# A change to a kernel

A Trainium2 kernel in raw Bass. Each change is traced through the code before it is run; then its result is given, and at the end why.

## The inputs

The reference program's inputs, by name, type and shape:

~~~text
dense_ctx: float32 [2048, 16]
ids: int32 [2048, 39]
tbl_0: float32 [12500, 16]
tbl_1: float32 [12500, 16]
tbl_2: float32 [12500, 16]
tbl_3: float32 [1250, 16]
tbl_4: float32 [1000, 16]
tbl_5: float32 [1000, 16]
tbl_6: float32 [125000, 16]
tbl_7: float32 [1000, 16]
tbl_8: float32 [125000, 16]
tbl_9: float32 [125000, 16]
tbl_10: float32 [125000, 16]
tbl_11: float32 [12500, 16]
tbl_12: float32 [1250, 16]
tbl_13: float32 [12500, 16]
tbl_14: float32 [1000, 16]
tbl_15: float32 [1250, 16]
tbl_16: float32 [1250, 16]
tbl_17: float32 [1250, 16]
tbl_18: float32 [125000, 16]
tbl_19: float32 [12500, 16]
tbl_20: float32 [1000, 16]
tbl_21: float32 [125000, 16]
tbl_22: float32 [125000, 16]
tbl_23: float32 [1250, 16]
tbl_24: float32 [125000, 16]
tbl_25: float32 [1000, 16]
tbl_26: float32 [1000, 16]
tbl_27: float32 [12500, 16]
tbl_28: float32 [1000, 16]
tbl_29: float32 [1000, 16]
tbl_30: float32 [12500, 16]
tbl_31: float32 [125000, 16]
tbl_32: float32 [1000, 16]
tbl_33: float32 [1250, 16]
tbl_34: float32 [1000, 16]
tbl_35: float32 [1000, 16]
tbl_36: float32 [1000, 16]
tbl_37: float32 [125000, 16]
tbl_38: float32 [1000, 16]
W_top1: float32 [272, 512]
b_top1: float32 [512]
W_top2: float32 [512, 256]
b_top2: float32 [256]
W_top3: float32 [256, 1]
L0_rec_W0: float32 [1521, 128]
L0_rec_W1: float32 [2496, 128]
L0_rec_W2: float32 [2496, 128]
L0_rec_b0: float32 [128]
L0_rec_b1: float32 [128]
L0_rec_b2: float32 [128]
~~~

## The kernel

This version passes the check below. Lines that stand in the diff are not repeated here, as marked.

~~~python
from contextlib import ExitStack
# ... lines 2 to 7 stand in the diff
AX = mybir.AxisListType
FIELDS, DIM, BATCH = 39, 16, 2048
P = 128
HALF = 64
TILE = 512
BLOCKS = BATCH // P
D_PER_TILE = TILE // P
TILES = DIM // D_PER_TILE
COLS = BATCH * DIM
SHIFTS = FIELDS // 2 + 1
PAIR_CHUNKS = 7
# ... lines 19 to 31 stand in the diff
            return ctx.enter_context(nc.sbuf_tensor(name, shape, dt))
        def sem(name):
            return ctx.enter_context(nc.semaphore(name))
        ident = sb("ident", [P, P])
        ids = sb("ids_block", [P, FIELDS], U32)
        rows = sb("embedding_rows", [P, FIELDS * DIM])
        x_out = sb("x_out", [FIELDS, 2, TILE])
# ... lines 39 to 71 stand in the diff
        top1_bank = bank[3:7]
        top2_bank = bank[0:2]
        y_bank = bank[7]
        x_rows = nc.dram_tensor("x_rows", [X_ROWS, COLS], F32, kind="Internal").ap()
        ident_zero = sem("ident_zero")
# ... lines 77 to 85 stand in the diff
        gathered = sem("rows_gathered")
        transposed = sem("x_transposed")
        x_copied = sem("x_copied")
# ... lines 89 to 104 stand in the diff
        top2_out = sem("top2_out")
        y_made = sem("y_made")
        y_copied = sem("y_copied")
        y_stored = sem("y_stored")
        block = ctx.enter_context(nc.Block())
        def over_blocks(eng, body):
            body(0)
            with eng.Fori(1, LAST) as b:
                body(b)
            body(LAST)
        def last(b):
            return isinstance(b, int) and b == LAST
        def first(b):
            return isinstance(b, int) and b == 0
# ... lines 119 to 124 stand in the diff
            pool.wait_ge(ident_zero, 1)
            pool.affine_select(out=ident[:, :], in_=ident[:, :], compare_op=ALU.not_equal, fill=1.0,
                               base=0, pattern=[[-1, P]], channel_multiplier=1).then_inc(ident_ready, 1)
            def gather(b):
                if not first(b):
                    pool.wait_ge(gathered, b * (FIELDS * 16))
                pool.dma_start(ids[:, :], t["ids"][bass.ds(b * P, P), :]).then_inc(ids_loaded, 16)
                pool.wait_ge(ids_loaded, b * 16 + 16)
                if not first(b):
                    pool.wait_ge(transposed, b * TILES)
                pool.sem_inc(ids_in_place, 1)
                for f in range(FIELDS):
                    pool.indirect_dma_start(
                        out=rows[:, f * DIM:(f + 1) * DIM], out_offset=None, in_=t["tbl"][f],
                        in_offset=bass.IndirectOffsetOnAxis(ap=ids[:, f:f + 1], axis=0),
                    ).then_inc(gathered, 16)
# ... lines 141 to 163 stand in the diff
                for odd in range(2):
                    sp.dma_start(x_wide[odd * HALF:(odd + 1) * HALF, j % 2, :, :],
                                 x_window(odd, 2, WIDE_CHUNKS, 0, col, lead=HALF)
# ... lines 167 to 253 stand in the diff
        def _(pe):
            def transposes(b, j):
                n = b * TILES + j
                if not (first(b) and j < 2):
                    pe.wait_ge(x_copied, n - 1)
                    pe.sem_inc(x_bank_free, 1)
                bank_ = x_bank[j % 2]
                by_d = rows[:, :].rearrange("p (f d) -> p d f", d=DIM)
                for k in range(D_PER_TILE):
# ... lines 263 to 290 stand in the diff
                        pe.wait_ge(gathered, b * (FIELDS * 16) + 2 * FIELDS * 16)
                    if j >= TILES // 2 and not last(b):
                        transposes(b + 1, 2 * j - TILES)
# ... lines 294 to 312 stand in the diff
            def top_layers23(q):
                pe.wait_ge(top1_out, 4 * q + 4)
                if q:
                    pe.wait_ge(top2_out, 2 * q)
                for m in range(TOP2 // P):
                    for k in range(TOP1 // P):
                        ins = nc.tensor.matmul(top2_bank[m][:, :], wt2[:, k, m * P:(m + 1) * P],
                                               act1[:, q % 2, k, :], start=(k == 0), stop=(k == TOP1 // P - 1))
                    ins.then_inc(top2_made, 1)
                pe.wait_ge(top2_out, 2 * q + 2)
                if q:
                    pe.wait_ge(y_copied, q)
                for k in range(TOP2 // P):
# ... lines 326 to 334 stand in the diff
            for q in range(groups):
                if q + 1 < groups:
                    top_layer1(q + 1)
# ... lines 338 to 344 stand in the diff
                if j >= 2:
                    act.wait_ge(x_stored[j - 2], b * 32 + 32)
                elif not first(b):
                    act.wait_ge(x_stored[j + 2], b * 32)
                nc.scalar.activation(x_out[:, j % 2, :], x_bank[j % 2][0:FIELDS, :], ACT.Copy).then_inc(x_copied, 1)
                act.wait_ge(x_copied, n + 1)
                col = b * (P * DIM) + j * TILE
# ... lines 352 to 385 stand in the diff
                    if q >= 2 and m == 0:
                        act.wait_ge(top2_made, 2 * (q - 1))
# ... lines 388 to 394 stand in the diff
                    finish_top1(q + 1)
                for m in range(TOP2 // P):
                    act.wait_ge(top2_made, 2 * q + m + 1)
                    if q and m == 0:
                        act.wait_ge(y_made, q)
                    nc.scalar.activation(act2[:, m, :], top2_bank[m][:, :], ACT.Relu,
                                         bias=bt2[:, m:m + 1]).then_inc(top2_out, 1)
                act.wait_ge(y_made, q + 1)
                nc.scalar.activation(y_row[:, q * TILE:(q + 1) * TILE], y_bank[0:1, :], ACT.Copy).then_inc(y_copied, 1)
def kernel(**inputs):
    import numpy as np
    import concourse.bacc as bacc
# ... lines 407 to 413 stand in the diff
        "ids": given["ids"],
        "dense": np.ascontiguousarray(given["dense_ctx"].T),
        "W0": W0[(f * FIELDS + partner).ravel()].reshape(shape),
        "W0_mirror": W0[(partner * FIELDS + f).ravel()].reshape(shape),
        "W1": given["L0_rec_W1"], "W2": given["L0_rec_W2"],
        "b0": given["L0_rec_b0"], "b1": given["L0_rec_b1"], "b2": given["L0_rec_b2"],
        "Wt1": given["W_top1"], "bt1": given["b_top1"], "Wt2": given["W_top2"], "bt2": given["b_top2"],
        "Wt3": given["W_top3"],
    }
    for i in range(FIELDS):
        arrays[f"tbl_{i}"] = given[f"tbl_{i}"]
    nc = bacc.Bacc("TRN2", target_bir_lowering=False, num_devices=1)
    t = {n: nc.dram_tensor(f"in_{n}", a.shape, mybir.dt.from_np(a.dtype), kind="ExternalInput").ap()
         for n, a in arrays.items()}
    t["ids"] = t["ids"].bitcast(U32)
    t["tbl"] = [t[f"tbl_{i}"] for i in range(FIELDS)]
    t["out"] = nc.dram_tensor("out_y", (BATCH, 1), F32, kind="ExternalOutput").ap()
    build(nc, t)
    r = run_bass_kernel_spmd(nc, [{f"in_{n}": a for n, a in arrays.items()}], core_ids=[0])
    return r.results[0]["out_y"]
~~~

## The check

Each version is built for the chip and then run in the instruction-level simulator with its race detector on. The run must end, and the outputs must be finite and agree with the reference within bounds. A version can fail by a data race, a semaphore race, a deadlock, NaN or inf, wrong values, a read of memory that it has not written, or a refusal by the build. The simulator fills memory that was never written with NaN and refuses most reads of bytes that still belong to an earlier tile.

## Change 1, to the kernel above

~~~diff
--- before.py
+++ after.py
@@ -2,6 +2,7 @@
 import concourse.bass as bass
 from concourse import mybir
 F32 = mybir.dt.float32
+F32R = mybir.dt.float32r
 U32 = mybir.dt.uint32
 ALU = mybir.AluOpType
 ACT = mybir.ActivationFunctionType
@@ -19,13 +20,34 @@
 PAIR_GROUPS = 3
 PAIR_ROWS = PAIR_GROUPS * FIELDS
 WIDE_CHUNKS = (FIELDS + 1) // 2
-X_ROWS = FIELDS + SHIFTS - 1
-WIDE_RING = 8
-PAIR_RING = 4
+X_ROWS = FIELDS + PAIR_GROUPS * PAIR_CHUNKS - 1
+UNIT = 2
+CHUNKS = (PAIR_CHUNKS, WIDE_CHUNKS, WIDE_CHUNKS)
+SPLIT = ((1,), (1, 4, 7), (1, 3, 5, 7))
+FULL_RING = 4
+SPLIT_RING = 2
 TOP1, TOP2, DENSE = 512, 256, 16
 LAST = BLOCKS - 1
 def pair_rows(c):
-    return PAIR_ROWS if c else 2 * FIELDS
+    return PAIR_ROWS if c < PAIR_CHUNKS - 1 else 2 * FIELDS
+def shift(c, g):
+    return 3 * c + (1, 0, 2)[g]
+def units(layer):
+    return [(u, u * UNIT, min(u * UNIT + UNIT, CHUNKS[layer])) for u in range(-(-CHUNKS[layer] // UNIT))]
+def is_split(layer, u):
+    return u in SPLIT[layer]
+def units_before(layer, u, split):
+    order = [(l, v) for l in (1, 0, 2) for v, _, _ in units(l)]
+    return sum(is_split(*x) == split for x in order[:order.index((layer, u))])
+def weight_slot(layer, c):
+    kind = is_split(layer, c // UNIT)
+    return sum(is_split(layer, k // UNIT) == kind for k in range(c))
+PER_TILE = {k: sum(is_split(l, u) == k for l in range(3) for u, _, _ in units(l)) for k in (False, True)}
+AHEAD = {k: sum(is_split(0, u) == k for u, _, _ in units(0)) for k in (False, True)}
+SPLIT_CHUNKS = [sum(is_split(l, c // UNIT) for c in range(CHUNKS[l])) for l in range(3)]
+FINISH2_AT, FINISH0_AT = 1, 1
+assert len(SPLIT[1]) > FINISH2_AT and len(SPLIT[2]) > FINISH0_AT
+assert TILES * PER_TILE[False] % FULL_RING == 0 and TILES * PER_TILE[True] % SPLIT_RING == 0
 def build(nc, t):
     with ExitStack() as ctx:
         def sb(name, shape, dt=F32):
@@ -39,33 +61,43 @@
         x_base = sb("x_base", [PAIR_ROWS, TILE])
         x_pairs = sb("x_pairs", [PAIR_ROWS, PAIR_CHUNKS, TILE])
         x_wide = sb("x_wide", [P, 2, WIDE_CHUNKS, TILE])
-        pair_z = sb("pair_products", [PAIR_ROWS, PAIR_RING, TILE])
-        wide_z = sb("wide_products", [P, WIDE_RING, TILE])
+        z_full = sb("z_full", [P, FULL_RING, UNIT, TILE])
+        z_split = sb("z_split", [P, SPLIT_RING, UNIT, TILE])
+        z_hi = sb("z_hi", [P, SPLIT_RING, UNIT, TILE], F32R)
+        z_lo = sb("z_lo", [P, SPLIT_RING, UNIT, TILE], F32R)
         h1 = sb("h1_twice", [P, TILE])
         h2 = sb("h2_twice", [P, TILE])
-        w0 = sb("w0", [PAIR_ROWS, PAIR_CHUNKS, P])
-        w0_mirror = sb("w0_mirror", [PAIR_ROWS, PAIR_CHUNKS, P])
-        w1 = sb("w1", [P, WIDE_CHUNKS, P])
-        w2 = sb("w2", [P, WIDE_CHUNKS, P])
+        w_full = [sb(f"w{l}_full", [P, CHUNKS[l] - SPLIT_CHUNKS[l], P]) for l in range(3)]
+        w_hi = [sb(f"w{l}_hi", [P, SPLIT_CHUNKS[l], P], F32R) for l in range(3)]
+        w_lo = [sb(f"w{l}_lo", [P, SPLIT_CHUNKS[l], P], F32R) for l in range(3)]
         b0 = sb("b0", [P, 1])
         b1 = sb("b1", [P, 1])
         b2 = sb("b2", [P, 1])
-        wt1 = sb("wt1", [P, 2, TOP1])
-        wt1_dense = sb("wt1_dense", [DENSE, TOP1])
-        wt2 = sb("wt2", [P, TOP1 // P, TOP2])
-        wt3 = sb("wt3", [P, TOP2 // P])
         bt1 = sb("bt1", [P, TOP1 // P])
         bt2 = sb("bt2", [P, TOP2 // P])
+        wt3 = sb("wt3", [P, TOP2 // P])
         direct01 = sb("direct01", [P, 2, TILE])
         direct2 = sb("direct2", [P, TILE])
-        part01 = sb("part01", [P, TILES, P])
-        part2 = sb("part2", [P, TILES, P])
+        part01 = sb("part01", [P, P])
+        part2 = sb("part2", [P, P])
         tower01 = sb("tower01", [P, BATCH])
         tower2 = sb("tower2", [P, BATCH])
-        dense = x_pairs[0:DENSE, 0:BATCH // TILE, :].rearrange("p a n -> p (a n)")
-        act1 = x_wide[:, 0, 0:2 * TOP1 // P, :].rearrange("p (s m) n -> p s m n", s=2)
-        act2 = x_wide[:, 0, 8:8 + TOP2 // P, :]
-        y_row = x_wide[0:1, 0, 12:16, :].rearrange("p a n -> p (a n)")
+        stage = x_wide[:, 1, :, :].rearrange("p c n -> p (c n)")
+        at = 0
+        w_raw = []
+        for l in range(3):
+            w_raw.append(stage[:, at:at + CHUNKS[l] * P].rearrange("p (c s) -> p c s", s=P))
+            at += CHUNKS[l] * P
+        w0_mirror = stage[:, at:at + PAIR_CHUNKS * P].rearrange("p (c s) -> p c s", s=P)
+        late = x_pairs[:, :, :].rearrange("p c n -> p (c n)")
+        wt1_dense = late[0:DENSE, 0:TOP1]
+        free = x_wide[:, 0, :, :].rearrange("p c n -> p (c n)")
+        wt1 = free[:, 0:2 * TOP1].rearrange("p (k s) -> p k s", k=2)
+        wt2 = free[:, 2 * TOP1:4 * TOP1].rearrange("p (k s) -> p k s", k=TOP1 // P)
+        dense = late[0:DENSE, TOP1:TOP1 + BATCH]
+        act1 = x_wide[:, 0, 4:12, :].rearrange("p (s m) n -> p s m n", s=2)
+        act2 = x_wide[:, 0, 12:12 + TOP2 // P, :]
+        y_row = x_wide[0:1, 0, 14:18, :].rearrange("p a n -> p (a n)")
         bank = [ctx.enter_context(nc.psum_tensor(f"bank{i}", [P, TILE], F32)) for i in range(8)]
         acc0, acc1, acc2 = bank[0:3]
         x_bank = bank[3:5]
@@ -77,9 +109,11 @@
         ident_ready = sem("ident_ready")
         cin_weights = sem("cin_weights_loaded")
         top_weights = sem("top_weights_loaded")
-        dense_loaded = sem("dense_loaded")
-        w0_ready = sem("w0_ready")
-        pad_ready = sem("pad_ready")
+        biases_loaded = sem("biases_loaded")
+        pad_zero = sem("pad_zero")
+        w0_added = sem("w0_added")
+        w_hi_made = sem("w_hi_made")
+        weights_ready = sem("weights_ready")
         ids_loaded = sem("ids_loaded")
         ids_in_place = sem("ids_in_place")
         x_bank_free = sem("x_bank_free")
@@ -89,16 +123,17 @@
         x_stored = [sem(f"x_stored{i}") for i in range(TILES)]
         pairs_loaded = sem("x_pairs_loaded")
         wide_loaded = [sem(f"x_wide_loaded{i}") for i in range(2)]
-        pair_made = sem("pair_products_made")
-        pair_used = sem("pair_products_used")
-        wide_made = sem("wide_products_made")
-        wide_used = sem("wide_products_used")
+        full_made = sem("full_units_made")
+        full_used = sem("full_units_used")
+        z_made = sem("split_z_made")
+        hi_made = sem("split_hi_made")
+        lo_made = sem("split_lo_made")
+        split_used = sem("split_units_used")
         out0 = sem("layer0_out")
         out1 = sem("layer1_out")
         out2 = sem("layer2_out")
-        part01_made = sem("part01_made")
-        part2_made = sem("part2_made")
-        tower_made = sem("tower_made")
+        sums01 = sem("tower01_sums")
+        sums2 = sem("tower2_sums")
         top1_made = sem("top1_made")
         top1_out = sem("top1_out")
         top2_made = sem("top2_made")
@@ -119,6 +154,25 @@
         def x_window(row, row_step, count, rows_in, col, lead=None):
             outer = [COLS, rows_in] if lead is None else [0, lead]
             return bass.AP(x_rows.tensor, row * COLS + col, [outer, [row_step * COLS, count], [1, TILE]])
+        def unit_no(b, j, layer, u):
+            kind = is_split(layer, u)
+            if layer == 0:
+                if first(b) and j == 0:
+                    return sum(is_split(0, v) == kind for v in range(u))
+                j = j - 1
+            n = AHEAD[kind] + j * PER_TILE[kind] + units_before(layer, u, kind)
+            if last(b) and j == TILES - 1 and layer == 2:
+                n -= AHEAD[kind]
+            return n if first(b) else b * (TILES * PER_TILE[kind]) + n
+        def slot(b, j, layer, u):
+            n = unit_no(b if isinstance(b, int) else 1, j, layer, u)
+            return n % (SPLIT_RING if is_split(layer, u) else FULL_RING)
+        def wait_z_made(eng, b, j, layer):
+            u = units(layer)[-1][0]
+            eng.wait_ge(z_made if is_split(layer, u) else full_made, unit_no(b, j, layer, u) + 1)
+        def wait_accumulated(eng, b, j, layer):
+            u = units(layer)[-1][0]
+            eng.wait_ge(split_used if is_split(layer, u) else full_used, unit_no(b, j, layer, u) + 1)
         @block.gpsimd
         def _(pool):
             pool.memset(ident[:, :], 0.0).then_inc(ident_zero, 1)
@@ -141,23 +195,32 @@
             over_blocks(pool, gather)
         @block.sync
         def _(sp):
-            sp.dma_start(w0[:, :, :], t["W0"].rearrange("c r s -> r c s")).then_inc(cin_weights, 16)
-            sp.dma_start(w0_mirror[:, :, :], t["W0_mirror"].rearrange("c r s -> r c s")).then_inc(cin_weights, 16)
+            sp.wait_ge(pad_zero, 1)
+            sp.dma_start(w_raw[0][0:PAIR_ROWS, :, :], t["W0"].rearrange("c r s -> r c s")).then_inc(cin_weights, 16)
+            mirror = t["W0_mirror"].rearrange("c r s -> r c s")
+            for g in (0, 2):
+                part = slice(g * FIELDS, (g + 1) * FIELDS)
+                sp.dma_start(w0_mirror[part, 0, :], mirror[part, 0, :]).then_inc(cin_weights, 16)
+            sp.dma_start(w0_mirror[0:PAIR_ROWS, 1:PAIR_CHUNKS, :],
+                         mirror[:, 1:PAIR_CHUNKS, :]).then_inc(cin_weights, 16)
             full = (WIDE_CHUNKS - 1) * P
-            for w, src in ((w1, t["W1"]), (w2, t["W2"])):
+            for w, src in ((w_raw[1], t["W1"]), (w_raw[2], t["W2"])):
                 sp.dma_start(w[:, 0:WIDE_CHUNKS - 1, :],
                              src[0:full, :].rearrange("(c r) s -> r c s", r=P)).then_inc(cin_weights, 16)
                 sp.dma_start(w[0:HALF, WIDE_CHUNKS - 1, :], src[full:full + HALF, :]).then_inc(cin_weights, 16)
             for b, src in ((b0, t["b0"]), (b1, t["b1"]), (b2, t["b2"])):
-                sp.dma_start(b[:, :], src.rearrange("(p o) -> p o", o=1)).then_inc(cin_weights, 16)
+                sp.dma_start(b[:, :], src.rearrange("(p o) -> p o", o=1)).then_inc(biases_loaded, 16)
+            with nc.allow_non_contiguous_dma(reason="a few hundred words, once"):
+                for dst, src in ((wt3, t["Wt3"].rearrange("(k r) o -> r (k o)", r=P)),
+                                 (bt1, t["bt1"].rearrange("(k r) -> r k", r=P)),
+                                 (bt2, t["bt2"].rearrange("(k r) -> r k", r=P))):
+                    sp.dma_start(dst[:, :], src).then_inc(biases_loaded, 16)
             def load_pairs(b, j, col):
                 sp.wait_ge(x_stored[j], b * 32 + 32)
                 for g in range(PAIR_GROUPS):
                     part = slice(g * FIELDS, (g + 1) * FIELDS)
                     sp.dma_start(x_base[part, :], x_rows[0:FIELDS, bass.ds(col, TILE)]).then_inc(pairs_loaded, 16)
-                    c = 0 if g < 2 else 1
-                    sp.dma_start(x_pairs[part, c:PAIR_CHUNKS, :],
-                                 x_window(3 * c + 1 - g, 3, PAIR_CHUNKS - c, FIELDS, col)
+                    sp.dma_start(x_pairs[part, :, :], x_window(shift(0, g), 3, PAIR_CHUNKS, FIELDS, col)
                                  ).then_inc(pairs_loaded, 16)
             def load_wide(b, j, col):
                 sp.wait_ge(x_stored[j], b * 32 + 32)
@@ -167,87 +230,125 @@
                                  ).then_inc(wide_loaded[j % 2], 16)
             load_pairs(0, 0, 0)
             load_wide(0, 0, 0)
-            for w in range(2):
-                sp.dma_start(wt1[:, w, :], t["Wt1"][w * P:(w + 1) * P, :]).then_inc(top_weights, 16)
-            sp.dma_start(wt1_dense[:, :], t["Wt1"][2 * P:2 * P + DENSE, :]).then_inc(top_weights, 16)
-            sp.dma_start(wt2[:, :, :], t["Wt2"].rearrange("(k r) s -> r k s", r=P)).then_inc(top_weights, 16)
-            for dst, src in ((wt3, t["Wt3"].rearrange("(k r) o -> r (k o)", r=P)),
-                             (bt1, t["bt1"].rearrange("(k r) -> r k", r=P)),
-                             (bt2, t["bt2"].rearrange("(k r) -> r k", r=P))):
-                with nc.allow_non_contiguous_dma(reason="a few hundred words, once"):
-                    sp.dma_start(dst[:, :], src).then_inc(top_weights, 16)
             def loads(b):
                 for j in range(TILES):
                     nb, nj = (b, j + 1) if j + 1 < TILES else (b + 1, 0)
                     if last(b) and j + 1 == TILES:
                         continue
                     col = b * (P * DIM) + (j + 1) * TILE
-                    sp.wait_ge(pair_made, b * (TILES * PAIR_CHUNKS) + (j + 1) * PAIR_CHUNKS)
+                    wait_z_made(sp, b, j, 0)
                     load_pairs(nb, nj, col)
-                    if not (first(b) and j == 0):
-                        sp.wait_ge(wide_made, b * (TILES * 2 * WIDE_CHUNKS) + j * 2 * WIDE_CHUNKS)
+                    if j:
+                        wait_z_made(sp, b, j - 1, 2)
+                    elif not first(b):
+                        wait_z_made(sp, b - 1, TILES - 1, 2)
+                    else:
+                        sp.wait_ge(weights_ready, 1)
                     load_wide(nb, nj, col)
             over_blocks(sp, loads)
-            sp.wait_ge(pair_made, BLOCKS * TILES * PAIR_CHUNKS)
-            sp.dma_start(dense, t["dense"]).then_inc(dense_loaded, 16)
+            wait_z_made(sp, LAST, TILES - 1, 0)
+            sp.dma_start(dense, t["dense"]).then_inc(top_weights, 16)
+            sp.dma_start(wt1_dense, t["Wt1"][2 * P:2 * P + DENSE, :]).then_inc(top_weights, 16)
+            wait_z_made(sp, LAST, TILES - 2, 2)
+            sp.dma_start(wt1, t["Wt1"][0:2 * P, :].rearrange("(k r) s -> r k s", r=P)).then_inc(top_weights, 16)
+            sp.dma_start(wt2, t["Wt2"].rearrange("(k r) s -> r k s", r=P)).then_inc(top_weights, 16)
             sp.wait_ge(y_copied, BATCH // TILE)
             sp.dma_start(t["out"].rearrange("b o -> o b"), y_row).then_inc(y_stored, 16)
             sp.wait_ge(y_stored, 16)
         @block.vector
         def _(dve):
-            nc.vector.memset(w1[HALF:P, WIDE_CHUNKS - 1, :], 0.0).then_inc(pad_ready, 1)
-            nc.vector.memset(w2[HALF:P, WIDE_CHUNKS - 1, :], 0.0).then_inc(pad_ready, 1)
-            dve.wait_ge(cin_weights, 16 * 9)
-            nc.vector.tensor_tensor(w0[0:FIELDS, 0, :], w0[0:FIELDS, 0, :], w0_mirror[0:FIELDS, 0, :], ALU.add)
-            nc.vector.tensor_tensor(w0[:, 1:PAIR_CHUNKS, :], w0[:, 1:PAIR_CHUNKS, :],
-                                    w0_mirror[:, 1:PAIR_CHUNKS, :], ALU.add).then_inc(w0_ready, 1)
-            def pair_products(b, j):
-                base = b * (TILES * PAIR_CHUNKS) + j * PAIR_CHUNKS
-                dve.wait_ge(pairs_loaded, b * (TILES * 96) + (j + 1) * 96)
-                for c in range(PAIR_CHUNKS):
-                    n = j * PAIR_CHUNKS + c
-                    if not (first(b) and n < PAIR_RING):
-                        dve.wait_ge(pair_used, base + c + 1 - PAIR_RING)
-                    r = pair_rows(c)
-                    nc.vector.tensor_tensor(pair_z[0:r, n % PAIR_RING, :], x_base[0:r, :], x_pairs[0:r, c, :],
-                                            ALU.mult).then_inc(pair_made, 1)
-            def wide_products(b, j, layer, h):
-                for c in range(WIDE_CHUNKS):
-                    n = (2 * j + layer - 1) * WIDE_CHUNKS + c
-                    if not (first(b) and n < WIDE_RING):
-                        dve.wait_ge(wide_used, b * (TILES * 2 * WIDE_CHUNKS) + n + 1 - WIDE_RING)
-                    nc.vector.tensor_tensor(wide_z[:, n % WIDE_RING, :], x_wide[:, j % 2, c, :], h[:, :],
-                                            ALU.mult).then_inc(wide_made, 1)
+            nc.vector.memset(w0_mirror[:, 0, :], 0.0)
+            nc.vector.memset(w_raw[1][HALF:P, WIDE_CHUNKS - 1, :], 0.0)
+            nc.vector.memset(w_raw[2][HALF:P, WIDE_CHUNKS - 1, :], 0.0).then_inc(pad_zero, 1)
+            dve.wait_ge(cin_weights, 16 * 8)
+            dve.wait_ge(pad_zero, 1)
+            r = slice(0, PAIR_ROWS)
+            nc.vector.tensor_tensor(w_raw[0][r, :, :], w_raw[0][r, :, :], w0_mirror[r, :, :],
+                                    ALU.add).then_inc(w0_added, 1)
+            dve.wait_ge(w0_added, 1)
+            hi_steps = 0
+            for layer in range(3):
+                r = slice(0, P if layer else PAIR_ROWS)
+                for u, c0, c1 in units(layer):
+                    s0 = weight_slot(layer, c0)
+                    s1 = s0 + c1 - c0
+                    raw = w_raw[layer][r, c0:c1, :]
+                    if not is_split(layer, u):
+                        nc.vector.tensor_copy(w_full[layer][r, s0:s1, :], raw)
+                        continue
+                    hi, lo = w_hi[layer][r, s0:s1, :], w_lo[layer][r, s0:s1, :]
+                    nc.vector.tensor_copy(hi, raw).then_inc(w_hi_made, 1)
+                    hi_steps += 1
+                    dve.wait_ge(w_hi_made, hi_steps)
+                    nc.vector.tensor_tensor(lo, raw, hi.bitcast(F32), ALU.subtract)
+            nc.vector.memset(part01[:, :], 0.0).then_inc(weights_ready, 1)
+            def make_z(b, j, layer, u, c0, c1, h):
+                r = slice(0, P if layer else PAIR_ROWS)
+                n = unit_no(b, j, layer, u)
+                ring, made = (z_split, z_made) if is_split(layer, u) else (z_full, full_made)
+                if is_split(layer, u):
+                    if not (first(b) and n < SPLIT_RING):
+                        dve.wait_ge(hi_made, n + 1 - SPLIT_RING)
+                elif not (first(b) and n < FULL_RING):
+                    dve.wait_ge(full_used, n + 1 - FULL_RING)
+                fields = x_wide[r, j % 2, c0:c1, :] if layer else x_pairs[r, c0:c1, :]
+                nc.vector.tensor_tensor(ring[r, slot(b, j, layer, u), 0:c1 - c0, :], fields,
+                                        h[r, :].unsqueeze(1).to_broadcast([r.stop, c1 - c0, TILE]),
+                                        ALU.mult).then_inc(made, 1)
+            def make_lo(b, j, layer, u, c0, c1):
+                r = slice(0, P if layer else PAIR_ROWS)
+                n = unit_no(b, j, layer, u)
+                dve.wait_ge(hi_made, n + 1)
+                if not (first(b) and n < SPLIT_RING):
+                    dve.wait_ge(split_used, n + 1 - SPLIT_RING)
+                k, m = slot(b, j, layer, u), slice(0, c1 - c0)
+                nc.vector.tensor_tensor(z_lo[r, k, m, :], z_split[r, k, m, :], z_hi[r, k, m, :].bitcast(F32),
+                                        ALU.subtract).then_inc(lo_made, 1)
+            def products(b, j, layer, h, owed=None):
+                for unit in units(layer):
+                    make_z(b, j, layer, *unit, h)
+                    if owed:
+                        make_lo(*owed)
+                    owed = (b, j, layer, *unit) if is_split(layer, unit[0]) else None
+                return owed
+            def sum_tile(source, part, tower, b, j, made):
+                by_row = source.rearrange("p (d b) -> p b d", b=P)
+                block_ = tower[:, bass.ds(b * P, P)]
+                if j == 0:
+                    nc.vector.tensor_reduce(block_, by_row, AX.X, ALU.add).then_inc(made, 1)
+                    return
+                nc.vector.tensor_reduce(part[:, :], by_row, AX.X, ALU.add).then_inc(made, 1)
+                dve.wait_ge(made, b * (2 * TILES - 1) + 2 * j)
+                nc.vector.tensor_tensor(block_, block_, part[:, :], ALU.add).then_inc(made, 1)
             def sum_layer2(b, j):
                 dve.wait_ge(out2, b * TILES + j + 1)
-                nc.vector.tensor_reduce(part2[:, j % TILES, :], direct2[:, :].rearrange("p (d b) -> p b d", b=P),
-                                        AX.X, ALU.add).then_inc(part2_made, 1)
-                if j % TILES == TILES - 1:
-                    dve.wait_ge(part2_made, b * TILES + j + 1)
-                    at = b * P if j > 0 else b * P - P
-                    nc.vector.tensor_reduce(tower2[:, bass.ds(at, P)], part2[:, :, :].rearrange("p j b -> p b j"),
-                                            AX.X, ALU.add).then_inc(tower_made, 1)
-            pair_products(0, 0)
+                sum_tile(direct2[:, :], part2, tower2, b, j, sums2)
+            def sum_layers01(b, j):
+                dve.wait_ge(out0, b * (3 * TILES) + 3 * j + 3)
+                dve.wait_ge(out1, b * (3 * TILES) + 3 * j + 3)
+                sum_tile(direct01[:, j % 2, :], part01, tower01, b, j, sums01)
+            dve.wait_ge(pairs_loaded, 96)
+            products(0, 0, 0, x_base)
             def body(b):
                 for j in range(TILES):
                     t3 = b * (3 * TILES) + 3 * j
                     dve.wait_ge(out0, t3 + 2)
                     dve.wait_ge(wide_loaded[j % 2], b * (TILES * 16) + (j // 2 + 1) * 32)
-                    wide_products(b, j, 1, h1)
+                    owed = products(b, j, 1, h1)
                     if not (last(b) and j + 1 == TILES):
-                        pair_products(b, j + 1)
-                    if not (first(b) and j == 0):
+                        dve.wait_ge(pairs_loaded, b * (TILES * 96) + (j + 2) * 96)
+                        owed = products(b, j + 1, 0, x_base, owed)
+                    if owed:
+                        make_lo(*owed)
+                    if j:
                         sum_layer2(b, j - 1)
+                    elif not first(b):
+                        sum_layer2(b - 1, TILES - 1)
                     dve.wait_ge(out1, t3 + 2)
-                    wide_products(b, j, 2, h2)
-                    dve.wait_ge(out0, t3 + 3)
-                    dve.wait_ge(out1, t3 + 3)
-                    nc.vector.tensor_reduce(part01[:, j, :],
-                                            direct01[:, j % 2, :].rearrange("p (d b) -> p b d", b=P),
-                                            AX.X, ALU.add).then_inc(part01_made, 1)
-                dve.wait_ge(part01_made, b * TILES + TILES)
-                nc.vector.tensor_reduce(tower01[:, bass.ds(b * P, P)], part01[:, :, :].rearrange("p j b -> p b j"),
-                                        AX.X, ALU.add).then_inc(tower_made, 1)
+                    owed = products(b, j, 2, h2)
+                    if owed:
+                        make_lo(*owed)
+                    sum_layers01(b, j)
             over_blocks(dve, body)
             sum_layer2(LAST, TILES - 1)
         @block.tensor
@@ -263,28 +364,37 @@
                     ins = nc.tensor.transpose(bank_[0:FIELDS, k * P:(k + 1) * P],
                                               by_d[:, j * D_PER_TILE + k, :], ident[:, :])
                 ins.then_inc(transposed, 1)
-            def layer0(b, j):
-                base = b * (TILES * PAIR_CHUNKS) + j * PAIR_CHUNKS
-                if not (first(b) and j == 0):
-                    pe.wait_ge(out0, b * (3 * TILES) + 3 * j)
-                for c in range(PAIR_CHUNKS):
-                    r = pair_rows(c)
-                    pe.wait_ge(pair_made, base + c + 1)
-                    nc.tensor.matmul(acc0[:, :], w0[0:r, c, :], pair_z[0:r, (j * PAIR_CHUNKS + c) % PAIR_RING, :],
-                                     start=(c == 0), stop=(c == PAIR_CHUNKS - 1)).then_inc(pair_used, 1)
-            def wide_layer(b, j, layer, w, acc):
-                for c in range(WIDE_CHUNKS):
-                    n = (2 * j + layer - 1) * WIDE_CHUNKS + c
-                    pe.wait_ge(wide_made, b * (TILES * 2 * WIDE_CHUNKS) + n + 1)
-                    nc.tensor.matmul(acc[:, :], w[:, c, :], wide_z[:, n % WIDE_RING, :],
-                                     start=(c == 0), stop=(c == WIDE_CHUNKS - 1)).then_inc(wide_used, 1)
+            def contract(b, j, layer, acc):
+                end = CHUNKS[layer] - 1
+                for u, c0, c1 in units(layer):
+                    n, k = unit_no(b, j, layer, u), slot(b, j, layer, u)
+                    rows_of = [P if layer else pair_rows(c) for c in range(c0, c1)]
+                    if not is_split(layer, u):
+                        pe.wait_ge(full_made, n + 1)
+                        for c in range(c0, c1):
+                            r = rows_of[c - c0]
+                            ins = nc.tensor.matmul(acc[:, :], w_full[layer][0:r, weight_slot(layer, c), :],
+                                                   z_full[0:r, k, c - c0, :], start=(c == 0), stop=(c == end))
+                        ins.then_inc(full_used, 1)
+                        continue
+                    pe.wait_ge(hi_made, n + 1)
+                    for c in range(c0, c1):
+                        r = rows_of[c - c0]
+                        for w in (w_hi, w_lo):
+                            nc.tensor.matmul(acc[:, :], w[layer][0:r, weight_slot(layer, c), :],
+                                             z_hi[0:r, k, c - c0, :], start=(c == 0 and w is w_hi), stop=False)
+                    pe.wait_ge(lo_made, n + 1)
+                    for c in range(c0, c1):
+                        r = rows_of[c - c0]
+                        ins = nc.tensor.matmul(acc[:, :], w_hi[layer][0:r, weight_slot(layer, c), :],
+                                               z_lo[0:r, k, c - c0, :], start=False, stop=(c == end))
+                    ins.then_inc(split_used, 1)
             pe.wait_ge(ident_ready, 1)
             pe.wait_ge(gathered, FIELDS * 16)
             for j in range(TILES):
                 transposes(0, j)
-            pe.wait_ge(w0_ready, 1)
-            layer0(0, 0)
-            pe.wait_ge(pad_ready, 2)
+            pe.wait_ge(weights_ready, 1)
+            contract(0, 0, 0, acc0)
             def body(b):
                 for j in range(TILES):
                     if j == TILES // 2 and not last(b):
@@ -294,19 +404,20 @@
                         transposes(b + 1, 2 * j - TILES + 1)
                     if not (first(b) and j == 0):
                         pe.wait_ge(out1, b * (3 * TILES) + 3 * j)
-                    wide_layer(b, j, 1, w1, acc1)
+                    contract(b, j, 1, acc1)
                     if not (last(b) and j + 1 == TILES):
-                        layer0(b, j + 1)
+                        pe.wait_ge(out0, b * (3 * TILES) + 3 * j + 3)
+                        contract(b, j + 1, 0, acc0)
                     if not (first(b) and j == 0):
                         pe.wait_ge(out2, b * TILES + j)
-                    wide_layer(b, j, 2, w2, acc2)
+                    contract(b, j, 2, acc2)
             over_blocks(pe, body)
             def top_layer1(q):
                 if q:
                     pe.wait_ge(top1_out, 4 * q)
                 for m in range(TOP1 // P):
-                    for k, (w, x) in enumerate(((wt1[:, 0, :], tower01), (wt1[:, 1, :], tower2),
-                                                (wt1_dense[:, :], dense))):
+                    for k, (w, x) in enumerate(((wt1[:, 0, :], tower01[:, :]), (wt1_dense, dense),
+                                                (wt1[:, 1, :], tower2[:, :]))):
                         ins = nc.tensor.matmul(top1_bank[m][:, :], w[:, m * P:(m + 1) * P],
                                                x[:, q * TILE:(q + 1) * TILE], start=(k == 0), stop=(k == 2))
                     ins.then_inc(top1_made, 1)
@@ -326,9 +437,10 @@
                     ins = nc.tensor.matmul(y_bank[0:1, :], wt3[:, k:k + 1], act2[:, k, :],
                                            start=(k == 0), stop=(k == TOP2 // P - 1))
                 ins.then_inc(y_made, 1)
-            pe.wait_ge(top_weights, 16 * 7)
-            pe.wait_ge(dense_loaded, 16)
-            pe.wait_ge(tower_made, 2 * BLOCKS)
+            pe.wait_ge(biases_loaded, 16 * 6)
+            pe.wait_ge(top_weights, 16 * 4)
+            pe.wait_ge(sums01, BLOCKS * (2 * TILES - 1))
+            pe.wait_ge(sums2, BLOCKS * (2 * TILES - 1))
             pe.wait_ge(x_copied, BLOCKS * TILES)
             groups = BATCH // TILE
             top_layer1(0)
@@ -338,7 +450,6 @@
                 top_layers23(q)
         @block.scalar
         def _(act):
-            act.wait_ge(cin_weights, 16 * 9)
             def store_x(b, j):
                 n = b * TILES + j
                 act.wait_ge(transposed, n + 1)
@@ -352,34 +463,63 @@
                 act.dma_start(x_rows[0:FIELDS, bass.ds(col, TILE)], x_out[:, j % 2, :]).then_inc(x_stored[j], 16)
                 act.dma_start(x_rows[FIELDS:X_ROWS, bass.ds(col, TILE)],
                               x_out[0:X_ROWS - FIELDS, j % 2, :]).then_inc(x_stored[j], 16)
+            def round_z(b, j, layer, u):
+                (_, c0, c1), r = units(layer)[u], slice(0, P if layer else PAIR_ROWS)
+                n, k, m = unit_no(b, j, layer, u), slot(b, j, layer, u), slice(0, c1 - c0)
+                act.wait_ge(z_made, n + 1)
+                if not (first(b) and n < SPLIT_RING):
+                    act.wait_ge(split_used, n + 1 - SPLIT_RING)
+                nc.scalar.activation(z_hi[r, k, m, :], z_split[r, k, m, :], ACT.Copy).then_inc(hi_made, 1)
             def finish_layer(acc, bias, h, direct, done):
                 low, high = slice(0, HALF), slice(HALF, P)
                 nc.scalar.activation(h[low, :], acc[low, :], ACT.Relu, bias=bias[low, :]).then_inc(done, 1)
                 nc.scalar.activation(h[high, :], acc[low, :], ACT.Relu, bias=bias[low, :]).then_inc(done, 1)
                 nc.scalar.activation(direct, acc[high, :], ACT.Relu, bias=bias[high, :]).then_inc(done, 1)
             def finish0(b, j):
-                act.wait_ge(pair_used, b * (TILES * PAIR_CHUNKS) + (j + 1) * PAIR_CHUNKS)
-                if not (first(b) and j < 2):
-                    act.wait_ge(part01_made, b * TILES + j - 1)
+                wait_accumulated(act, b, j, 0)
+                if j >= 2:
+                    act.wait_ge(sums01, b * (2 * TILES - 1) + (2 * j - 3))
+                elif not first(b):
+                    act.wait_ge(sums01, b * (2 * TILES - 1) + (2 * j - 2))
                 finish_layer(acc0, b0, h1, direct01[0:HALF, j % 2, :], out0)
+            def finish1(b, j):
+                wait_accumulated(act, b, j, 1)
+                finish_layer(acc1, b1, h2, direct01[HALF:P, j % 2, :], out1)
+            def finish2(b, j):
+                wait_accumulated(act, b, j, 2)
+                if j:
+                    act.wait_ge(sums2, b * (2 * TILES - 1) + (2 * j - 1))
+                elif not first(b):
+                    act.wait_ge(sums2, b * (2 * TILES - 1))
+                nc.scalar.activation(direct2[:, :], acc2[:, :], ACT.Relu, bias=b2[:, :]).then_inc(out2, 1)
+            act.wait_ge(biases_loaded, 16 * 6)
             for j in range(TILES):
                 store_x(0, j)
+            for u in SPLIT[0]:
+                round_z(0, 0, 0, u)
             finish0(0, 0)
             def body(b):
                 for j in range(TILES):
-                    if j >= TILES // 2 and not last(b):
-                        store_x(b + 1, 2 * j - TILES)
-                        store_x(b + 1, 2 * j - TILES + 1)
-                    done = b * (TILES * 2 * WIDE_CHUNKS) + 2 * j * WIDE_CHUNKS
-                    act.wait_ge(wide_used, done + WIDE_CHUNKS)
-                    finish_layer(acc1, b1, h2, direct01[HALF:P, j % 2, :], out1)
+                    for i, u in enumerate(SPLIT[1]):
+                        if i == FINISH2_AT:
+                            if j:
+                                finish2(b, j - 1)
+                            elif not first(b):
+                                finish2(b - 1, TILES - 1)
+                            if j >= TILES // 2 and not last(b):
+                                store_x(b + 1, 2 * j - TILES)
+                                store_x(b + 1, 2 * j - TILES + 1)
+                        round_z(b, j, 1, u)
                     if not (last(b) and j + 1 == TILES):
-                        finish0(b, j + 1)
-                    act.wait_ge(wide_used, done + 2 * WIDE_CHUNKS)
-                    if not (first(b) and j == 0):
-                        act.wait_ge(part2_made, b * TILES + j)
-                    nc.scalar.activation(direct2[:, :], acc2[:, :], ACT.Relu, bias=b2[:, :]).then_inc(out2, 1)
+                        for u in SPLIT[0]:
+                            round_z(b, j + 1, 0, u)
+                    finish1(b, j)
+                    for i, u in enumerate(SPLIT[2]):
+                        if i == FINISH0_AT and not (last(b) and j + 1 == TILES):
+                            finish0(b, j + 1)
+                        round_z(b, j, 2, u)
             over_blocks(act, body)
+            finish2(LAST, TILES - 1)
             def finish_top1(q):
                 for m in range(TOP1 // P):
                     act.wait_ge(top1_made, 4 * q + m + 1)
@@ -388,7 +528,6 @@
                     nc.scalar.activation(act1[:, q % 2, m, :], top1_bank[m][:, :], ACT.Relu,
                                          bias=bt1[:, m:m + 1]).then_inc(top1_out, 1)
             groups = BATCH // TILE
-            act.wait_ge(top_weights, 16 * 7)
             finish_top1(0)
             for q in range(groups):
                 if q + 1 < groups:
@@ -407,7 +546,7 @@
     from concourse.bass_utils import run_bass_kernel_spmd
     given = {k: np.ascontiguousarray(v) for k, v in inputs.items()}
     c, g, f = np.meshgrid(np.arange(PAIR_CHUNKS), np.arange(PAIR_GROUPS), np.arange(FIELDS), indexing="ij")
-    partner = (f + 3 * c + 1 - g) % FIELDS
+    partner = (f + np.vectorize(shift)(c, g)) % FIELDS
     shape = (PAIR_CHUNKS, PAIR_ROWS, P)
     W0 = given["L0_rec_W0"]
     arrays = {
~~~

### Trace

1. Hunks in order.
   - Constants: `X_ROWS` becomes 39+21-1=59, plus units, split sets and `unit_no` helpers.
   - SBUF: `z_full`, `z_split`, `z_hi`, `z_lo`, `w_full/w_hi/w_lo`; raw weights staged in `x_wide[:,1]`; top weights moved into `x_wide[:,0]` and `x_pairs`.
   - Semaphores: `pad_zero`, `w0_added`, `w_hi_made`, `weights_ready`, `biases_loaded`, `full_*`, `z/hi/lo_made`, `split_used`, `sums01/2`.
   - SP: loads and gates. DVE: weight split, products, tower sums. PE: `contract`. ACT: `round_z` and reordered finishes. Host: `partner`.

2. Space, in bytes per partition: ident, ids, rows and x_out 7260; x_base 2048; x_pairs 14336; x_wide 81920; z_full 16384; the three split rings 24576; h1 and h2 4096; weights 15872+8192+8192; small ones about 44; directs 6144; parts 1024; towers 16384. The sum is 206472. The Trainium skill gives about 208 KiB usable, so about 6,300 remain.
   The stage needs 54·128=6912 of 10240 words. In slot 0, wt1 and wt2 take chunks 0–3, act1 4–11, act2 12–13, y_row 14–17. `late` uses 2560 of 3584 words. All views are disjoint.

3. Pair geometry. `shift(0,g)` is 1,0,2 and the chunk step is 3. Chunk 6 holds 19,18,20, and `pair_rows(6)=78` drops shift 20. The matmuls thus cover shifts 0..19 once. The highest window row is 2+18+38=58, inside 59, and `x_out[0:20]` fills rows 39..58. The mirror must vanish for shift 0, which is g=1 of chunk 0: `for g in (0, 2)` skips it and the memset supplies zeros. Host and window use the same `shift`.

4. Weight setup. SP waits `pad_zero` before any DMA over the memsets. `cin_weights` receives 1+2+1+2+2=8 DMAs, matching `16 * 8`. The layer 0 add is followed by `dve.wait_ge(w0_added, 1)`. Is `hi` read too early for `lo`? `dve.wait_ge(w_hi_made, hi_steps)` stands between them, which the skill's warning on same-engine read-after-write calls for. The last increment is on the part01 memset; Vector is a strict FIFO, so it follows the copies. PE waits `weights_ready`, and SP waits it before the first load into slot 1, where the stage lies.

5. Numbering. Layers have 4, 10, 10 units; split counts are 1,3,4; `PER_TILE` is 16 full and 8 split; `AHEAD` is 3 and 1. DVE order is layer 0 of tile 0, then layer 1(j), layer 0(j+1), layer 2(j). Full units: block 0 tile 0 layer 0 takes 0,1,2; layer 1 starts at 3 and takes seven, 3..9; layer 0(1) takes 10..12; layer 2(0) takes 13..18; tile 1 starts at 19=3+16. Middle: layer 0 of tile (b,0), u=3, gives 64b+3-16+9=64b-4. Block b layer 1 begins at 64b+3 and six layer 2 units precede it, so the last layer 0 unit is 64b-4. Last tile: layer 2 subtracts `AHEAD`, since layer 0 is absent. Slots repeat because 64 and 32 divide by the rings. The form with b-1 at run-time b=1 gives block 0's numbers.

6. Ring hazards. z_full unit n waits `full_used` n-3. z_split unit n waits `hi_made` n-1, for ACT's read; the other reader, `make_lo(n-2)`, is covered by the wait for `hi_made` n in `make_lo(n-1)`, since ACT's `round_z(n-1)` waited for `make_z(n-1)`, which follows `make_lo(n-2)` on DVE. z_hi is rewritten after `split_used`, which PE raises only after `lo_made`, hence after DVE's read. z_lo waits `split_used`. `make_lo` reads z_split after `hi_made`, which follows `z_made`. Each reuse has an ordering edge.

7. Could the delayed lo deadlock? PE at layer 1 u1 waits for lo of u1, which DVE issues after `make_z` of u2. That full unit needs a full unit four earlier, before u1 in PE order, so it is free. Every layer's last unit is full, so `owed` is None at boundaries. ACT rounds layer 1 u1, does `finish2(j-1)` (all its lo parts were issued in the previous body), then u4, u7, layer 0(j+1) u1, then finish1. DVE reaches layer 0(j+1) without out1, so `round_z` there is fed before finish1. `sum_layer2(j-1)` needs out2, already issued earlier on ACT. finish0(j+1) needs layer 0 accumulated, and PE does that before layer 2(j). No cycle appears.

8. The moved `store_x`. At j=2 PE transposes (b+1,0) and (b+1,1), requiring copies of tiles 2 and 3 of block b, already made; ACT then stores both. At j=3 PE needs those copies. SP's load of (b+1,0) at j=3 waits `x_stored[0]`, raised from j=2. The order holds.

9. Sums. Each block adds 1+2+2+2=7. For j=2 the reduce brings the count to 4, and `wait_ge(made, 7b+4)` matches; it also covers the earlier tower add. finish0(b,2) waits 7b+1, after tile 0's read; finish0(b,4) waits 7b+5, after tile 2's; finish0(b,1) waits 7b. finish2(b,1) waits 7b+1 and finish2(b,0) waits 7b. direct01's upper half is guarded by the earlier finish0 on ACT.

10. Overwriting h and PSUM. finish1(j) overwrites h2 after layer 1(j) is accumulated, whose products follow layer 2(j-1) on DVE. finish0(j+1) overwrites h1 after layer 0(j+1), which follows layer 1(j). PE waits out0 3j+3, out1 3j and out2 j before restarting a bank. `start` falls on full unit 0 and `stop` on a full last unit, so no group is cleared twice.

11. Loads and tail. `load_pairs` waits the last full layer 0 unit, so earlier split reads on DVE are past. `load_wide` waits layer 2 of j-1, the same slot. Tail: dense and wt1_dense follow layer 0 of the last tile; wt1 and wt2 follow layer 2 of tile 2, slot 0's last reader. `top_weights` counts 4 and `biases_loaded` 6. PE waits 16·7 on both sums, freeing banks 0–7 with the retained `x_copied` wait.

12. Legality and values. ACT and DVE write z_hi and z_lo as F32R; DVE writes the weights likewise, so both matmul operands are F32R in split units. Rows 0:117 are written by the same slice. hi·hi, lo·hi and hi·lo omit only lo·lo, a tiny term. Broadcasting with step 0 on a read names no partition out of range. The Trainium skill does not say how F32R mixes with F32 in a group; both accumulate fp32 in PSUM.

13. Forecast: no printed line gives a race, stall or bad count. The riskiest new access is DVE rewriting z_split two units later, closed by `dve.wait_ge(hi_made, n + 1 - SPLIT_RING)` for ACT's read and by the `hi_made` wait in `make_lo(n-1)` for DVE's own. The remaining doubt is builder treatment of F32R. A pass is expected.

Verdict before the run: it passes the check (chance of passing: 77 in 100).

### Result

The version passed the check.

## Why change 1 passed

A near version deadlocked:

~~~text
DeadlockException: Deadlock detected!
simulate(): machine quiescent with 41 timeline(s) still parked — deadlock:
  core 0 I-1986: parked on SemWait { wait: SyncWait { sync_type: semaphore, id: 123, ant_name: Some("full_units_used"), wait_mode: sem_ge_imm, wait_value: Some(1019), wait_reg: None }, receive_overhead_ns: 7 }
  core 0 I-3648: parked on SemWait { wait: SyncWait { sync_type: semaphore, id: 122, ant_name: Some("full_units_made"), wait_mode: sem_ge_imm, wait_value: Some(1022), wait_reg: None }, receive_overhead_ns: 29 }
~~~

From that version to this one (the hunks that bear on the fault; 4 others are left out):

~~~diff
--- before.py
+++ after.py
@@ -162,7 +162,10 @@
                 j = j - 1
             n = AHEAD[kind] + j * PER_TILE[kind] + units_before(layer, u, kind)
+            if last(b) and j == TILES - 1 and layer == 2:
+                n -= AHEAD[kind]
             return n if first(b) else b * (TILES * PER_TILE[kind]) + n
-        def slot(layer, j, u):
-            return unit_no(0, j, layer, u) % (SPLIT_RING if is_split(layer, u) else FULL_RING)
+        def slot(b, j, layer, u):
+            n = unit_no(b if isinstance(b, int) else 1, j, layer, u)
+            return n % (SPLIT_RING if is_split(layer, u) else FULL_RING)
         def wait_z_made(eng, b, j, layer):
             u = units(layer)[-1][0]
~~~

The easiest place to break is the unit numbering at the very end. Normally layer 0 of the next tile runs between layers 1 and 2; in the last tile of the last block it is skipped by `if not (last(b) and j + 1 == TILES)`. `units_before` still counts its three full units. The line that corrects this is `n -= AHEAD[kind]`.

Block 15 starts at 960, and its last layer 1 takes full units 1011 to 1017. Layer 2 is therefore really 1018 to 1023, 1024 units in all. Without the subtraction its first unit is called 1021. PE then waits for `full_units_made` 1022 while Vector has made only 1019. Vector goes on to its next full unit, called 1022, and waits for `full_units_used` 1019, but PE has used 1018. These are exactly the two parked values, so the message with the code pins the cycle; the rule is from the code: a wait must name a count that its partner can reach.

The new `slot` takes `b` because 1018 uses slot 2. The old form gave 61 modulo 4, slot 1, which unit 1017 had used, and the wait for 1015 uses alone would not cover that, though Vector's earlier wait on `out1` does; that mixture was not run.

The trace in hindsight. The forecast was right. Step 5 decided it: it ran the numbers through the first tile and a block boundary and stated that in the last tile "layer 2 subtracts `AHEAD`, since layer 0 is absent". It did not write out 1018 to 1023, and step 13 named the z_split rewrite as the riskiest access instead of this count. The pass settles, for the build and simulator, step 12's doubt about F32R and F32 matmuls in one group, and the space total of step 2. It settles nothing about the chip.

To carry over. When units from interleaved layers share one running count, number the iteration that omits a layer by hand. Check that waits and ring slots both follow the reduced count.
